# A change to a kernel

A Trainium2 kernel in Tile for eight cores. Each change is traced through the code before it is run; then its result is given, and at the end why.

## The reference

~~~python
import numpy as np
import jax
import jax.numpy as jnp
def _softmax(x, axis=-1):
    return jax.nn.softmax(x, axis=axis)
def _gelu(x):
    return jax.nn.gelu(x, approximate=True)
def _silu(x):
    return jax.nn.silu(x)
def _sigmoid(x):
    return jax.nn.sigmoid(x)
def _layernorm(x, axis=-1, eps=1e-05):
    m = jnp.mean(x, axis=axis, keepdims=True)
    v = jnp.var(x, axis=axis, keepdims=True)
    return (x - m) / jnp.sqrt(v + eps)
def _scatter_add(tgt, idx, src, axis=0):
    return tgt.at[idx].add(src)
def _segment_sum(src, seg, n):
    return jax.ops.segment_sum(src, seg, n)
kernel_name = 'mk_adj_resnorm_d2_adj_r2_9b1f3f'
def setup_float32(seed: int=0):
    np.random.seed(seed)
    _w = jnp.asarray
    def _rec_inputs():
        import jax
        import jax.numpy as jnp
        _gk = jax.random.key(0)
        x = -0.000125 + 0.9999 * jax.random.normal(jax.random.fold_in(_gk, 1), (8, 1024, 256), jnp.float32)
        _a = jax.random.bernoulli(jax.random.fold_in(_gk, 2), 0.0078125, (1024, 1024))
        _af = _a.astype(jnp.float32)
        adj = _af
        return (x, adj)
    x, adj = _rec_inputs()
    def _L0_gnn_setup():
        import jax, jax.numpy as jnp
        import numpy as np
        ALPHA = 0.2
        key = jax.random.key(0)
        k0, k1, k2, k3 = jax.random.split(key, 4)
        B, N, C, F = (64, 512, 256, 256)
        x = jax.random.normal(k0, (B, N, C), dtype=jnp.float32)
        W = jax.random.normal(k1, (C, F), dtype=jnp.float32) * (1.414 / np.sqrt(C + F))
        a = jax.random.normal(k2, (2 * F, 1), dtype=jnp.float32) * (1.414 / np.sqrt(2 * F + 1))
        beta = jnp.ones((1,), dtype=jnp.float32)
        mask = (jax.random.uniform(k3, (N, N)) < 0.3).astype(jnp.float32)
        return {'x': x, 'W': W, 'a': a, 'beta': beta, 'mask': mask}
    _L0_gnn_all = _L0_gnn_setup()
    _L0_gnn_in = {k: v for k, v in _L0_gnn_all.items() if k in ('W', 'a', 'beta')}
    del _L0_gnn_all
    def _L1_gnn_setup():
        import jax, jax.numpy as jnp
        import numpy as np
        B, N, D, T = (64, 128, 256, 3)
        def _lin(v, W, b):
            return jnp.einsum('...i,oi->...o', v, W) + b
        key = jax.random.key(0)
        ks = jax.random.split(key, 12)
        s2 = 1.0 / np.sqrt(2 * D)
        s1 = 1.0 / np.sqrt(D)
        return {'x': jax.random.normal(ks[0], (B, N, D), jnp.float32), 'in_mat': jax.random.uniform(ks[1], (N, N), jnp.float32) / N, 'out_mat': jax.random.uniform(ks[2], (N, N), jnp.float32) / N, 'w3_w': jax.random.normal(ks[3], (D, 2 * D), jnp.float32) * s2, 'w3_b': jnp.zeros((D,), jnp.float32), 'u3_w': jax.random.normal(ks[4], (D, D), jnp.float32) * s1, 'u3_b': jnp.zeros((D,), jnp.float32), 'w4_w': jax.random.normal(ks[5], (D, 2 * D), jnp.float32) * s2, 'w4_b': jnp.zeros((D,), jnp.float32), 'w5_w': jax.random.normal(ks[6], (D, 2 * D), jnp.float32) * s2, 'w5_b': jnp.zeros((D,), jnp.float32), 'u5_w': jax.random.normal(ks[7], (D, D), jnp.float32) * s1, 'u5_b': jnp.zeros((D,), jnp.float32)}
    _L1_gnn_all = _L1_gnn_setup()
    _L1_gnn_in = {k: v for k, v in _L1_gnn_all.items() if k in ('w3_w', 'w3_b', 'u3_w', 'u3_b', 'w4_w', 'w4_b', 'w5_w', 'w5_b', 'u5_w', 'u5_b')}
    del _L1_gnn_all
    return {'x': x, 'adj': adj, 'L0_gnn_W': _L0_gnn_in['W'], 'L0_gnn_a': _L0_gnn_in['a'], 'L0_gnn_beta': _L0_gnn_in['beta'], 'L1_gnn_w3_w': _L1_gnn_in['w3_w'], 'L1_gnn_w3_b': _L1_gnn_in['w3_b'], 'L1_gnn_u3_w': _L1_gnn_in['u3_w'], 'L1_gnn_u3_b': _L1_gnn_in['u3_b'], 'L1_gnn_w4_w': _L1_gnn_in['w4_w'], 'L1_gnn_w4_b': _L1_gnn_in['w4_b'], 'L1_gnn_w5_w': _L1_gnn_in['w5_w'], 'L1_gnn_w5_b': _L1_gnn_in['w5_b'], 'L1_gnn_u5_w': _L1_gnn_in['u5_w'], 'L1_gnn_u5_b': _L1_gnn_in['u5_b']}
def reference_float32(x, adj, L0_gnn_W, L0_gnn_a, L0_gnn_beta, L1_gnn_w3_w, L1_gnn_w3_b, L1_gnn_u3_w, L1_gnn_u3_b, L1_gnn_w4_w, L1_gnn_w4_b, L1_gnn_w5_w, L1_gnn_w5_b, L1_gnn_u5_w, L1_gnn_u5_b):
    import jax
    import jax.numpy as jnp
    def _L0_gnn_ref(x, W, a, beta, mask):
        import jax, jax.numpy as jnp
        import numpy as np
        ALPHA = 0.2
        F_ = W.shape[1]
        h = jnp.einsum('bnc,cf->bnf', x, W)
        a1, a2 = (a[:F_, 0], a[F_:, 0])
        s1 = jnp.einsum('bnf,f->bn', h, a1)
        s2 = jnp.einsum('bnf,f->bn', h, a2)
        e = jax.nn.leaky_relu(s1[:, :, None] + s2[:, None, :], negative_slope=ALPHA)
        e = e * mask[None, :, :]
        att = jax.nn.softmax(e, axis=2)
        h_prime = jnp.einsum('bij,bjf->bif', att, h)
        return jax.nn.elu(h_prime + beta * h)
    def _L1_gnn_ref(x, in_mat, out_mat, w3_w, w3_b, u3_w, u3_b, w4_w, w4_b, w5_w, w5_b, u5_w, u5_b):
        import jax, jax.numpy as jnp
        import numpy as np
        B, N, D, T = (64, 128, 256, 3)
        def _lin(v, W, b):
            return jnp.einsum('...i,oi->...o', v, W) + b
        h = x
        for _ in range(T):
            a_in = jnp.einsum('nm,bmd->bnd', in_mat, h)
            a_out = jnp.einsum('nm,bmd->bnd', out_mat, h)
            av = jnp.concatenate([a_in, a_out], axis=-1)
            z = jax.nn.sigmoid(_lin(av, w3_w, w3_b) + _lin(h, u3_w, u3_b))
            r = jax.nn.sigmoid(_lin(av, w4_w, w4_b) + _lin(h, u3_w, u3_b))
            hv = jnp.tanh(_lin(av, w5_w, w5_b) + _lin(r * h, u5_w, u5_b))
            h = (1.0 - z) * h + z * hv
        return h
    x = _layernorm(x + _L0_gnn_ref(x, L0_gnn_W, L0_gnn_a, L0_gnn_beta, adj), axis=-1)
    x = _layernorm(x + _L1_gnn_ref(x, adj, adj, L1_gnn_w3_w, L1_gnn_w3_b, L1_gnn_u3_w, L1_gnn_u3_b, L1_gnn_w4_w, L1_gnn_w4_b, L1_gnn_w5_w, L1_gnn_w5_b, L1_gnn_u5_w, L1_gnn_u5_b), axis=-1)
    return x
_drawn_inputs = setup_float32
def setup_float32(seed=0):
    import zlib
    import numpy as np
    out = dict(_drawn_inputs(seed))
    spreads = {'L1_gnn_w3_b': (0.0, 0.304),
     'L1_gnn_u3_b': (0.0, 0.285),
     'L1_gnn_w4_b': (0.0, 0.8),
     'L1_gnn_w5_b': (0.0, 0.1),
     'L1_gnn_u5_b': (0.0, 0.1)}
    factors = {'L0_gnn_a': 3.332}
    for name, (base, spread) in spreads.items():
        noise = np.random.default_rng([zlib.crc32(name.encode()), seed]).standard_normal(out[name].shape)
        drawn = base * np.exp(spread * noise) if base else spread * noise
        out[name] = jnp.asarray(drawn.astype(out[name].dtype))
    for name, factor in factors.items():
        out[name] = (out[name] * factor).astype(out[name].dtype)
    return out
def setup_inputs():
    return {k: jnp.asarray(v).astype(jnp.bfloat16) for k, v in setup_float32(0).items()}
def reference(**inputs):
    out = reference_float32(**{k: v.astype(jnp.float32) for k, v in inputs.items()})
    return jax.tree.map(lambda v: v.astype(jnp.bfloat16), out)
~~~

## The kernel

This version passes the check below. Lines that stand in the diff are not repeated here, as marked.

~~~python
from contextlib import ExitStack
import concourse.bass as bass
import concourse.tile as tile
from concourse import mybir
from concourse.kernels.custom_comms.operand import get_peer_info
from concourse.libnrt import ArmIdentity
from concourse.masks import make_identity
F32 = mybir.dt.float32
BF = mybir.dt.bfloat16
HF = mybir.dt.float16
AF = mybir.ActivationFunctionType
OP = mybir.AluOpType
ET = mybir.EngineType
P = 128
N = 1024
D = 256
# ... lines 17 to 23 stand in the diff
    nc = tc.nc
    x = ins["x"][0]
    adj = ins["adj"]
    out = outs[0]
    groups = [list(range(8))]
    with (
        tc.sbuf_pool(name="const", bufs=1) as cst,
        tc.sbuf_pool(name="state", bufs=1) as st,
# ... lines 32 to 71 stand in the diff
        adjT_own = cst.tile([P, T, P], BF, name="adjT_own")
        adjT = cst.tile([P, T, T, P], BF, name="adjT")
        wT = {k: cst.tile([P, 2, D], BF, name="wT_" + k) for k in ("w4", "u3", "d3", "w5", "u5")}
        xT = cst.tile([P, 2, N], BF, name="xT")
        hext = cst.tile([P, T, D], BF, name="hext")
        s1 = cst.tile([P, T], F32, name="s1")
        s1_02 = cst.tile([P, T], F32, name="s1_02")
        s2b08 = cst.tile([P, N], HF, name="s2b08")
        s2b02 = cst.tile([P, N], HF, name="s2b02")
# ... lines 81 to 321 stand in the diff
    def route(a):
        return get_peer_info(a.pa, at[a.logical - a.logical % 8].pa)
    for arm in tc.SwitchCoreId([ET.Pool], n=128):
        rank = arm.logical % 8
        if rank:
            to = route(arm)
            cc.remote_dma(ev[:, rank - 1], og[:], remote_sem=cc.sems[ci], pid=to.peer_pid, routing_id=to.peer_routing_id, dma_engine_mask=to.peer_dma_mask)
        else:
            total = sum(bin(route(at[arm.logical + r]).peer_dma_mask).count("1") for r in range(1, 8))
            cc.wait_entry_barrier(synchronizes=[ev[:]])
            cc.wait_inc(cc.sems[ci], total, acquire=[ev[:]])
def adj_mm(nc, acc, hn, adjT, t, k, c):
    nc.tensor.matmul(acc[k][c][:], hn[:, t, k * P:(k + 1) * P], adjT[:, 4 * c:4 * c + 4, t, :], start=t == 0, stop=t == T - 1)
def evac(nc, aT, acc, c):
    nc.scalar.copy(aT[0][c][:], acc[0][c][:])
    nc.vector.tensor_copy(aT[1][c][:], acc[1][c][:])
def rstd(nc, sm, srcs, ag, nhalf):
    n = len(srcs)
    bn = sm.tile([P, n, 6], F32, tag=f"bn{n}", name="bn")
    for q, src in enumerate(srcs):
        nc.vector.bn_stats(bn[:, q, :], src)
        nc.vector.bn_aggr(ag[:, q, :], bn[:, q, :])
    ve = sm.tile([P, n], F32, tag=f"ve{n}", name="ve")
    nc.gpsimd.tensor_scalar(ve[:], ag[:, :, 1], EPS, None, OP.add)
    rs = sm.tile([P, n], F32, tag=f"rs{n}", name="rs")
    nc.gpsimd.tensor_tensor(rs[:], ve[:], nhalf[:, 0:n], OP.pow)
    return rs
~~~

## The check

Each version is built for the chip and then run in the instruction-level simulator with its race detector on. The run must end, and the outputs must be finite and agree with the reference within bounds. A version can fail by a data race, a semaphore race, a deadlock, NaN or inf, wrong values, a read of memory that it has not written, or a refusal by the build. The simulator fills memory that was never written with NaN and refuses most reads of bytes that still belong to an earlier tile. Tile gives a tile its slot at its first write; tiles of one tag take their slots in the order in which the code first writes them, while other ready work may be reordered; a deadlock over slots is found when the kernel is built. The race detector takes semaphore waits and drains, with what follows from them, as order. Queue order serves between TensorE's matmuls and transposes, except in the row-tile case below; on another engine it does not order a compute instruction's write after an earlier compute instruction's read, whatever the distance. It also counts as data races, when nothing orders them, two engines on one PSUM bank and 32-partition quadrant, reads included; two matmuls from different row tiles of one tiling mode into one bank and quadrant; and two Pool instructions in which different Q7 cores both read or both write the same 16 partitions, the cores being counted from each operand's start partition. A wait on an engine's compute instruction covers its earlier compute instructions. Most reads of SBUF or PSUM bytes last written under another tensor's name are refused, padding included.

## Change 1, to the kernel above

~~~diff
--- before.py
+++ after.py
@@ -17,7 +17,7 @@
 T = 8
 H = 512
 EPS = 1e-5
-LAST_CHUNKS = [(0, 512), (512, 256), (768, 256)]
+LAST_CHUNKS = [(0, 256), (256, 256), (512, 256), (768, 256)]
 def input_shard_spec():
     return {"x": (("core_a", "core_b", "hbm"), None, None)}
 def kernel(tc, ins, outs):
@@ -32,40 +32,52 @@
         tc.sbuf_pool(name="work", bufs=2) as wk,
         tc.sbuf_pool(name="att", bufs=3) as at,
         tc.sbuf_pool(name="small", bufs=6) as sm,
+        tc.psum_pool(name="psb", bufs=2) as psB,
+        tc.psum_pool(name="psa", bufs=1) as psA,
+        tc.manual_schedule(engines={ET.PE, ET.DVE, ET.Activation, ET.Pool, ET.SP}),
+        ExitStack() as stack,
     ):
         x_nat = cst.tile([P, T, D], BF, name="x_nat")
         xr = x.rearrange("(t p) d -> p t d", p=P)
-        wext = cst.tile([P, 2, D + 1], BF, name="wext")
+        w_nat = cst.tile([P, 2, D], BF, name="w_nat")
         arow = cst.tile([P, 512], BF, name="arow")
+        nc.sync.dma_start(out=w_nat[:], in_=ins["L0_gnn_W"].rearrange("(k p) f -> p k f", p=P))
+        nc.sync.dma_start(out=arow[:], in_=ins["L0_gnn_a"].rearrange("f o -> o f").broadcast_to([P, 512]))
         nc.sync.dma_start(out=x_nat[:, 0:4], in_=xr[:, 0:4])
-        nc.scalar.dma_start(out=wext[:, :, 0:D], in_=ins["L0_gnn_W"].rearrange("(k p) f -> p k f", p=P))
-        nc.scalar.dma_start(out=arow[:], in_=ins["L0_gnn_a"].rearrange("f o -> o f").broadcast_to([P, 512]))
         nc.sync.dma_start(out=x_nat[:, 4:8], in_=xr[:, 4:8])
         adj_nat = [cst.tile([P, N], BF, name=f"adj{t}") for t in range(T)]
         nc.sync.dma_start(out=adj_nat[0][:], in_=adj[0:P, :])
+        beta = cst.tile([P, 1], BF, name="beta")
+        nc.sync.dma_start(out=beta[:], in_=ins["L0_gnn_beta"].rearrange("(o f) -> o f", o=1).broadcast_to([P, 1]))
         pid = nc.sync.partition_id()
         adj_own = cst.tile([P, N], BF, name="adj_own")
         nc.sync.dma_start(out=adj_own[:], in_=adj[bass.ds(pid * P, P), :])
-        for t in range(1, T):
-            nc.sync.dma_start(out=adj_nat[t][:], in_=adj[t * P:(t + 1) * P, :])
-        beta = cst.tile([P, 1], BF, name="beta")
-        nc.gpsimd.dma_start(out=beta[:], in_=ins["L0_gnn_beta"].rearrange("(o f) -> o f", o=1).broadcast_to([P, 1]))
-        braw = cst.tile([P, 5, 2], BF, name="braw")
-        for k, nm in enumerate(("L1_gnn_w3_b", "L1_gnn_u3_b", "L1_gnn_w4_b", "L1_gnn_w5_b", "L1_gnn_u5_b")):
-            nc.gpsimd.dma_start(out=braw[:, k, :], in_=ins[nm].rearrange("(o p) -> p o", p=P))
         wraw = {}
         for nm, w in (("L1_gnn_w4_w", 512), ("L1_gnn_u3_w", 256), ("L1_gnn_w5_w", 512), ("L1_gnn_u5_w", 256), ("L1_gnn_w3_w", 512)):
             wraw[nm] = cst.tile([P, 2, w], BF, name="raw_" + nm)
-            nc.sync.dma_start(out=wraw[nm][:], in_=ins[nm].rearrange("(o p) i -> p o i", p=P))
+        def load_adj(*ts):
+            for t in ts:
+                nc.sync.dma_start(out=adj_nat[t][:], in_=adj[t * P:(t + 1) * P, :])
+        def load_w(*nms):
+            for nm in nms:
+                nc.sync.dma_start(out=wraw[nm][:], in_=ins[nm].rearrange("(o p) i -> p o i", p=P))
+        load_adj(1)
+        load_w("L1_gnn_w4_w", "L1_gnn_u3_w")
+        load_adj(2)
+        load_w("L1_gnn_w5_w", "L1_gnn_u5_w", "L1_gnn_w3_w")
+        load_adj(3, 4, 5, 6, 7)
+        braw = cst.tile([P, 5, 2], BF, name="braw")
+        for k, nm in enumerate(("L1_gnn_w3_b", "L1_gnn_u3_b", "L1_gnn_w4_b", "L1_gnn_w5_b", "L1_gnn_u5_b")):
+            nc.sync.dma_start(out=braw[:, k, :], in_=ins[nm].rearrange("(o p) -> p o", p=P))
         ident = cst.tile([P, P], BF, name="ident")
         make_identity(nc, ident[:])
-        nident = cst.tile([P, P], BF, name="nident")
-        nc.vector.tensor_scalar(nident[:], ident[:], -1.0, None, OP.mult)
         warm = cst.tile([P, H], BF, name="warm")
         nc.vector.memset(warm[:], 0.0)
         nhalf = cst.tile([P, 4], F32, name="nhalf")
         nc.vector.memset(nhalf[:], -0.5)
+        nident = cst.tile([P, P], BF, name="nident")
         betaf = cst.tile([P, 1], F32, name="betaf")
+        dgb = cst.tile([P, P], BF, name="dgb")
         bias_r = cst.tile([P, 2], F32, name="bias_r")
         bias_z = cst.tile([P, 2], F32, name="bias_z")
         bias_h = cst.tile([P, 2], F32, name="bias_h")
@@ -81,241 +93,350 @@
         hN = [st.tile([P, T, D], BF, name=f"hN{s}") for s in range(3)]
         hT = [st.tile([P, 2, N], BF, name=f"hT{s}") for s in range(3)]
         every = [st.tile([P, 7, w // P, D], BF, name=f"every{i}") for i, (_, w) in enumerate(LAST_CHUNKS)]
+        wp = psB.tile([P, H], F32, tag="hp", name="wp")
+        for q in range(9):
+            nc.tensor.matmul(wp[:], warm[:, 0:P], warm[:], start=True, stop=True)
+        wa = cst.tile([P, 2, 2], F32, name="wa")
+        wa1 = cst.tile([P, 2], BF, name="wa1")
+        wa2b = cst.tile([P, 2, P], BF, name="wa2b")
+        for a in (1, 0):
+            for k in range(2):
+                scr = wk.tile([P, D], F32, name="scr")
+                nc.vector.tensor_tensor_reduce(scr[:], w_nat[:, k, :], arow[:, a * D:(a + 1) * D], 1.0, 0.0, OP.mult, OP.add, wa[:, k, a:a + 1])
+                if a:
+                    nc.vector.tensor_copy(wa2b[:, k, :], wa[:, k, 1:2].broadcast_to([P, P]))
+        nc.vector.tensor_copy(wa1[:], wa[:, :, 0])
+        for c in range(2):
+            px = psB.tile([P, 2, H], BF, tag="tr", name="px")
+            for k in range(2):
+                for q in range(4):
+                    nc.tensor.transpose(px[:, k, q * P:(q + 1) * P], x_nat[:, 4 * c + q, k * P:(k + 1) * P], ident[:])
+            nc.vector.tensor_copy(xT[:, 0, c * H:(c + 1) * H], px[:, 0, :])
+            nc.scalar.copy(xT[:, 1, c * H:(c + 1) * H], px[:, 1, :])
+        ps1 = psA.tile([P, T], F32, tag="acc11", name="ps1")
+        for c in range(2):
+            cs = slice(c * H, (c + 1) * H)
+            p2 = psB.tile([P, H], F32, tag="hp", name="p2")
+            for k in range(2):
+                nc.tensor.matmul(p2[:], wa2b[:, k, :], xT[:, k, cs], start=k == 0, stop=k == 1)
+            nc.vector.tensor_scalar(s2b08[:, cs], p2[:], 0.8, None, OP.mult)
+            nc.scalar.mul(s2b02[:, cs], p2[:], 0.2)
+            for t in range(4 * c, 4 * c + 4):
+                for k in range(2):
+                    nc.tensor.matmul(ps1[:, t:t + 1], xT[:, k, t * P:(t + 1) * P], wa1[:, k:k + 1], start=k == 0, stop=k == 1)
+        nc.vector.tensor_copy(s1[:], ps1[:])
+        nc.vector.tensor_scalar(s1_02[:], ps1[:], 0.2, None, OP.mult)
+        def x_times_w(i):
+            ph = psA.tile([P, 2, D], F32, tag=f"acc{i % 2}{i // 2 % 2}", name="ph")
+            for q in range(2):
+                for k in range(2):
+                    nc.tensor.matmul(ph[:, q, :], xT[:, k, (2 * i + q) * P:(2 * i + q + 1) * P], w_nat[:, k, :], start=k == 0, stop=k == 1)
+            nc.scalar.copy(hext[:, 2 * i:2 * i + 2, :], ph[:])
+        x_times_w(0)
+        x_times_w(1)
+        pt = psB.tile([P, T, P], BF, tag="tr", name="pt")
+        for mt in range(T):
+            nc.tensor.transpose(pt[:, mt, :], adj_own[:, mt * P:(mt + 1) * P], ident[:])
+        nc.scalar.copy(adjT_own[:], pt[:])
+        agc = ExitStack()
+        cc = agc.enter_context(tc.collective(replica_groups=groups, shared_outs=[adjT[:]], sems=1))
+        (ag_sem,) = cc.sems
+        ag_inc = cc.remote_dma_broadcast_einops(adjT[:], adjT_own[:], remote_sem=ag_sem, repeat="R p t n -> S p R t n")
+        ag_cc = cc
+        x_times_w(2)
+        nc.gpsimd.tensor_copy(betaf[:], beta[:])
+        nc.gpsimd.tensor_scalar(dgb[:], ident[:], betaf[:], None, OP.mult)
+        nc.gpsimd.tensor_scalar(nident[:], ident[:], -1.0, None, OP.mult)
+        spec = {
+            "w4": [("L1_gnn_w4_w", 0, 1), ("L1_gnn_w4_w", 1, 1)],
+            "u3": [("L1_gnn_u3_w", 0, 1)],
+            "w5": [("L1_gnn_w5_w", 0, 1), ("L1_gnn_w5_w", 1, 1)],
+            "u5": [("L1_gnn_u5_w", 0, 1)],
+            "d3": [("L1_gnn_w3_w", 0, 1), ("L1_gnn_w3_w", 1, 1), ("L1_gnn_w4_w", 0, -1), ("L1_gnn_w4_w", 1, -1)],
+        }
+        def weights(key, slot):
+            pw = psA.tile([P, 2, D], F32, tag=slot, name="pw")
+            terms = spec[key]
+            for ik in range(2):
+                for o in range(2):
+                    for q, (nm, half, sg) in enumerate(terms):
+                        nc.tensor.matmul(pw[:, ik, o * P:(o + 1) * P], wraw[nm][:, o, half * D + ik * P:half * D + (ik + 1) * P],
+                                         ident[:] if sg > 0 else nident[:], start=q == 0, stop=q == len(terms) - 1)
+            nc.scalar.copy(wT[key][:], pw[:])
+        es, nmxs, pes, dens, rdgs, peTs, hps, ags, rss, nbs = ({} for _ in range(10))
+        def leaky(t):
+            lk = at.tile([P, N], HF, name="lk")
+            nc.vector.tensor_scalar(lk[:], s2b08[:], s1[:, t:t + 1], s1_02[:, t:t + 1], OP.add, OP.max)
+            nc.vector.tensor_tensor(lk[:], lk[:], s2b02[:], OP.add)
+            es[t] = lk
+        def masked(t):
+            e = at.tile([P, N], F32, name="e", bufs=2)
+            mx = sm.tile([P, 1], F32, name="mx")
+            nc.vector.tensor_tensor_reduce(e[:], es[t][:], adj_nat[t][:], 1.0, -3.0e38, OP.mult, OP.max, mx[:])
+            nmx = sm.tile([P, 1], F32, name="nmx")
+            nc.gpsimd.tensor_scalar(nmx[:], mx[:], -1.0, None, OP.mult)
+            pe = at.tile([P, N], BF, name="pe")
+            den = sm.tile([P, 1], F32, name="den")
+            nc.scalar.activation(pe[:], e[:], AF.Exp, bias=nmx[:], accum_out=den[:])
+            pes[t], dens[t] = pe, den
+        def normaliser(t):
+            rden = sm.tile([P, 1], F32, name="rden")
+            nc.vector.reciprocal(rden[:], dens[t][:])
+            dg = at.tile([P, P], BF, name="dg")
+            nc.vector.tensor_scalar(dg[:], ident[:], rden[:], None, OP.mult)
+            rdgs[t] = dg
+        def turn(t):
+            peT = at.tile([P, T, P], BF, name="peT")
+            for c in range(2):
+                ptr = psB.tile([P, 4, P], F32, tag="tr", name="ptr")
+                for j in range(4):
+                    nc.tensor.matmul(ptr[:, j, :], pes[t][:, (4 * c + j) * P:(4 * c + j + 1) * P], rdgs[t][:], start=True, stop=True)
+                nc.scalar.copy(peT[:, 4 * c:4 * c + 4, :], ptr[:])
+            peTs[t] = peT
+        def attend(t):
+            hp = psB.tile([P, D], F32, tag="hp", name="hp")
+            nc.tensor.matmul(hp[:], dgb[:], hext[:, t, :], start=True, stop=False)
+            for j in range(T):
+                nc.tensor.matmul(hp[:], peTs[t][:, j, :], hext[:, j, :], start=False, stop=j == T - 1)
+            hps[t] = hp
+        def elu_parts(t):
+            m = at.tile([P, D], BF, name="m")
+            nc.scalar.activation(m[:], hps[t][:], AF.Relu, scale=-1.0)
+            ex = at.tile([P, D], BF, name="ex")
+            nc.scalar.activation(ex[:], m[:], AF.Exp, scale=-1.0)
+            rss[t] = (m, ex)
+        def elu_sum(t):
+            hp = hps[t]
+            m, ex = rss[t]
+            for q, src in enumerate((x_nat[:, t, :], m[:], ex[:])):
+                nc.tensor.matmul(hp[:], ident[:], src, start=False, stop=q == 2, skip_group_check=True)
+        def stats(t):
+            ag = sm.tile([P, 1, 2], F32, name="ag")
+            rs = rstd(nc, sm, [hps[t][:]], ag, nhalf)
+            nb = sm.tile([P, 1], F32, name="nb")
+            nc.gpsimd.tensor_scalar(nb[:], ag[:, 0, 0:1], rs[:, 0:1], -1.0, OP.mult, OP.mult)
+            rss[t], nbs[t] = rs, nb
+        def norm(t):
+            nc.scalar.activation(hN[0][:, t, :], hps[t][:], AF.Identity, bias=nbs[t][:], scale=rss[t][:, 0:1])
+        pht = {}
+        def turn_h(t):
+            phT = psB.tile([P, 2, P], BF, tag="tr", name="phT")
+            for k in range(2):
+                nc.tensor.transpose(phT[:, k, :], hN[0][:, t, k * P:(k + 1) * P], ident[:])
+            pht[t] = phT
+        def keep_hT(t):
+            nc.vector.tensor_copy(hT[0][:, :, t * P:(t + 1) * P], pht[t][:])
+        acc = []
+        def first_adj(t):
+            if not acc:
+                acc.extend(new_acc(psA))
+            for k in range(2):
+                for c in range(2):
+                    adj_mm(nc, acc, hN[0], adjT, t, k, c)
+        adj_at = {5: [0], 6: [1], 7: [2], 8: [3], 9: [4, 5], 10: [6, 7]}
+        for t in range(T + 3):
+            if t < T:
+                leaky(t)
+            if 0 <= t - 3:
+                norm(t - 3)
+            if 0 <= t - 2 < T:
+                elu_parts(t - 2)
+            if 0 <= t - 1 < T:
+                normaliser(t - 1)
+                turn(t - 1)
+            if 0 <= t - 3:
+                turn_h(t - 3)
+            if 0 <= t - 2 < T:
+                elu_sum(t - 2)
+            if t < T:
+                masked(t)
+            if t == 0:
+                x_times_w(3)
+                nc.gpsimd.tensor_tensor(bias_z[:], braw[:, 0, :], braw[:, 1, :], OP.add)
+                nc.gpsimd.tensor_tensor(bias_r[:], braw[:, 2, :], braw[:, 1, :], OP.add)
+                nc.gpsimd.tensor_tensor(bias_h[:], braw[:, 3, :], braw[:, 4, :], OP.add)
+            if 0 <= t - 2 < T:
+                stats(t - 2)
+            if 0 <= t - 3:
+                keep_hT(t - 3)
+            if t == 1:
+                weights("w4", "acc00")
+                weights("u3", "acc10")
+            if t == 2:
+                weights("w5", "acc01")
+                weights("u5", "acc11")
+                weights("d3", "acc00")
+            if t == 4:
+                ag_cc.wait_inc(ag_sem, ag_inc, acquire=[adjT[:]])
+                agc.close()
+            for q in adj_at.get(t, ()):
+                first_adj(q)
+            if 0 <= t - 1 < T:
+                attend(t - 1)
+        def new_aT():
+            return [[wk.tile([P, H], BF, tag=f"aT{k}{c}", name=f"aT{k}{c}") for c in range(2)] for k in range(2)]
+        aT = new_aT()
+        for c in range(2):
+            evac(nc, aT, acc, c)
         for ev in every:
             nc.gpsimd.memset(ev[:], 0.0)
-        with tc.psum_pool(name="psb", bufs=2) as psB, tc.psum_pool(name="psa", bufs=1) as psA, tc.manual_schedule(engines={ET.PE}), ExitStack() as stack:
-            wp = psB.tile([P, H], F32, tag="hp", name="wp")
-            for q in range(6):
-                nc.tensor.matmul(wp[:], warm[:, 0:P], warm[:], start=True, stop=True)
-            wa = cst.tile([P, 2, 2], F32, name="wa")
-            wa2b = cst.tile([P, 2, P], BF, name="wa2b")
-            for a in (1, 0):
+        fs = [slice(f * P, (f + 1) * P) for f in range(2)]
+        class Chunk:
+            def __init__(self, s, n0, w, a):
+                self.s, self.n0, self.w, self.a = s, n0, w, a
+                self.ns = slice(n0, n0 + w)
+                self.last = s == 2
+                if self.last:
+                    self.hb = wk.tile([P, 2, w], BF, tag="hb", name="hb")
+                    nc.gpsimd.tensor_tensor(self.hb[:], hT[2][:, :, self.ns], hT[0][:, :, self.ns], OP.add)
+            def tiles(self, nm):
+                w = self.w
+                if self.last:
+                    t = psB.tile([P, 2, w], F32, tag="tr" if nm == "pr" else "hp", name=nm)
+                    return [t[:, f, :] for f in range(2)]
+                return [psB.tile([P, w], F32, tag=("tr", "hp")[f], name=f"{nm}{f}")[:] for f in range(2)]
+            def mm(self, dst, key, src, start, stop, f):
                 for k in range(2):
-                    scr = wk.tile([P, D], F32, name="scr")
-                    nc.vector.tensor_tensor_reduce(scr[:], wext[:, k, 0:D], arow[:, a * D:(a + 1) * D], 1.0, 0.0, OP.mult, OP.add, wa[:, k, a:a + 1])
-                    if a:
-                        nc.vector.tensor_copy(wa2b[:, k, :], wa[:, k, 1:2].broadcast_to([P, P]))
-                    else:
-                        nc.vector.tensor_copy(wext[:, k, D:D + 1], wa[:, k, 0:1])
-            for c in range(2):
-                px = psB.tile([P, 2, H], BF, tag="tr", name="px")
+                    nc.tensor.matmul(dst[f], wT[key][:, k, fs[f]], src[k], start=start and k == 0, stop=stop and k == 1, skip_group_check=True)
+            def u3(self):
+                self.pr = self.tiles("pr")
+                self.h = [hT[self.s][:, k, self.ns] for k in range(2)]
+                for f in range(2):
+                    self.mm(self.pr, "u3", self.h, True, False, f)
+            def reset(self):
+                w = self.w
+                self.r, self.z, self.rh, self.hv, self.zh = (wk.tile([P, 2, w], BF, tag=nm, name=nm) for nm in ("r", "z", "rh", "hv", "zh"))
+                for f in range(2):
+                    self.mm(self.pr, "w4", self.a, False, True, f)
+                    nc.scalar.activation(self.r[:, f, :], self.pr[f], AF.Sigmoid, bias=bias_r[:, f:f + 1])
+                    nc.vector.tensor_tensor(self.rh[:, f, :], self.r[:, f, :], self.h[f], OP.mult)
+                self.ph = self.tiles("ph")
+                for f in range(2):
+                    self.mm(self.ph, "w5", self.a, True, False, f)
+            def update(self):
+                for f in range(2):
+                    self.mm(self.pr, "d3", self.a, False, True, f)
+                    nc.scalar.activation(self.z[:, f, :], self.pr[f], AF.Sigmoid, bias=bias_z[:, f:f + 1])
+                hfull = hT[self.s][:, :, self.ns]
+                base = self.hb[:] if self.last else hfull
+                nc.vector.tensor_tensor(self.zh[:], self.z[:], hfull, OP.mult)
+                nc.vector.tensor_tensor(self.zh[:], base, self.zh[:], OP.subtract)
+            def new_h(self):
+                if self.last:
+                    self.hn = wk.tile([P, 2, self.w], BF, tag="hn", name="hn")[:]
+                else:
+                    self.hn = hT[self.s + 1][:, :, self.ns]
+                for f in range(2):
+                    self.mm(self.ph, "u5", [self.rh[:, k, :] for k in range(2)], False, True, f)
+                    nc.scalar.activation(self.hv[:, f, :], self.ph[f], AF.Tanh, bias=bias_h[:, f:f + 1])
+                    nc.vector.tensor_tensor(self.hv[:, f, :], self.z[:, f, :], self.hv[:, f, :], OP.mult)
+                    nc.vector.tensor_tensor(self.hn[:, f, :], self.hv[:, f, :], self.zh[:, f, :], OP.add)
+            def back(self, pool, tag):
+                nt = self.w // P
+                self.pn = pool.tile([P, nt, D], BF, tag=tag, name="pn")
                 for k in range(2):
-                    for q in range(4):
-                        nc.tensor.transpose(px[:, k, q * P:(q + 1) * P], x_nat[:, 4 * c + q, k * P:(k + 1) * P], ident[:])
-                if c == 0:
-                    nc.vector.tensor_copy(xT[:, :, 0:H], px[:])
-                else:
-                    nc.scalar.copy(xT[:, :, H:N], px[:])
-            for c in range(2):
-                cs = slice(c * H, (c + 1) * H)
-                p2 = psB.tile([P, H], F32, tag="hp", name="p2")
-                for k in range(2):
-                    nc.tensor.matmul(p2[:], wa2b[:, k, :], xT[:, k, cs], start=k == 0, stop=k == 1)
-                nc.vector.tensor_scalar(s2b08[:, cs], p2[:], 0.8, None, OP.mult)
-                nc.scalar.mul(s2b02[:, cs], p2[:], 0.2)
-            def x_times_w(t):
-                ph = psA.tile([P, D + 1], F32, tag=f"acc{t % 2}{t // 2 % 2}", name="ph")
-                for k in range(2):
-                    nc.tensor.matmul(ph[:], xT[:, k, t * P:(t + 1) * P], wext[:, k, :], start=k == 0, stop=k == 1)
-                nc.vector.tensor_copy(s1[:, t:t + 1], ph[:, D:D + 1])
-                nc.vector.tensor_scalar(s1_02[:, t:t + 1], ph[:, D:D + 1], 0.2, None, OP.mult)
-                nc.scalar.copy(hext[:, t, :], ph[:, 0:D])
-            for t in range(T):
-                x_times_w(t)
-            def own_adjacency():
-                pt = psB.tile([P, T, P], BF, tag="tr", name="pt")
-                for mt in range(T):
-                    nc.tensor.transpose(pt[:, mt, :], adj_own[:, mt * P:(mt + 1) * P], ident[:])
-                nc.scalar.copy(adjT_own[:], pt[:])
-                with tc.collective(replica_groups=groups, shared_outs=[adjT[:]], sems=1) as cc:
-                    (rs,) = cc.sems
-                    inc = cc.remote_dma_broadcast_einops(adjT[:], adjT_own[:], remote_sem=rs, repeat="R p t n -> S p R t n")
-                    cc.wait_inc(rs, inc, acquire=[adjT[:]])
-            own_adjacency()
-            nc.gpsimd.tensor_copy(betaf[:], beta[:])
-            nc.gpsimd.tensor_tensor(bias_z[:], braw[:, 0, :], braw[:, 1, :], OP.add)
-            nc.gpsimd.tensor_tensor(bias_r[:], braw[:, 2, :], braw[:, 1, :], OP.add)
-            nc.gpsimd.tensor_tensor(bias_h[:], braw[:, 3, :], braw[:, 4, :], OP.add)
-            spec = {
-                "w4": [("L1_gnn_w4_w", 0, 1), ("L1_gnn_w4_w", 1, 1)],
-                "u3": [("L1_gnn_u3_w", 0, 1)],
-                "w5": [("L1_gnn_w5_w", 0, 1), ("L1_gnn_w5_w", 1, 1)],
-                "u5": [("L1_gnn_u5_w", 0, 1)],
-                "d3": [("L1_gnn_w3_w", 0, 1), ("L1_gnn_w3_w", 1, 1), ("L1_gnn_w4_w", 0, -1), ("L1_gnn_w4_w", 1, -1)],
-            }
-            def weights(key, slot):
-                pw = psA.tile([P, 2, D], F32, tag=slot, name="pw")
-                terms = spec[key]
-                for ik in range(2):
-                    for o in range(2):
-                        for q, (nm, half, sg) in enumerate(terms):
-                            nc.tensor.matmul(pw[:, ik, o * P:(o + 1) * P], wraw[nm][:, o, half * D + ik * P:half * D + (ik + 1) * P],
-                                             ident[:] if sg > 0 else nident[:], start=q == 0, stop=q == len(terms) - 1)
-                nc.scalar.copy(wT[key][:], pw[:])
-            pes, peTs, dens, dgs = {}, {}, {}, {}
-            def scores(t):
-                lk = at.tile([P, N], HF, name="lk")
-                nc.vector.tensor_scalar(lk[:], s2b08[:], s1[:, t:t + 1], s1_02[:, t:t + 1], OP.add, OP.max)
-                nc.vector.tensor_tensor(lk[:], lk[:], s2b02[:], OP.add)
-                e = at.tile([P, N], F32, name="e", bufs=2)
-                mx = sm.tile([P, 1], F32, name="mx")
-                nc.vector.tensor_tensor_reduce(e[:], lk[:], adj_nat[t][:], 1.0, -3.0e38, OP.mult, OP.max, mx[:])
-                nmx = sm.tile([P, 1], F32, name="nmx")
-                nc.gpsimd.tensor_scalar(nmx[:], mx[:], -1.0, None, OP.mult)
-                pe = at.tile([P, N], BF, name="pe")
-                den = sm.tile([P, 1], F32, name="den")
-                nc.scalar.activation(pe[:], e[:], AF.Exp, bias=nmx[:], accum_out=den[:])
-                rden = sm.tile([P, 1], F32, name="rden")
-                nc.vector.reciprocal(rden[:], den[:])
-                dg = at.tile([P, P], BF, name="dg")
-                nc.vector.tensor_scalar(dg[:], ident[:], den[:], betaf[:], OP.mult, OP.mult)
-                pes[t], dens[t], dgs[t] = pe, rden, dg
-            def turn(t):
-                ptr = psB.tile([P, T, P], BF, tag="tr", name="ptr")
-                for j in range(T):
-                    nc.tensor.transpose(ptr[:, j, :], pes[t][:, j * P:(j + 1) * P], ident[:])
-                peT = at.tile([P, T, P], BF, name="peT")
-                nc.scalar.copy(peT[:], ptr[:])
-                peTs[t] = peT
-            def attend(t):
-                hp = psB.tile([P, D], F32, tag="hp", name="hp")
-                nc.tensor.matmul(hp[:], dgs[t][:], hext[:, t, :], start=True, stop=False)
-                for j in range(T):
-                    nc.tensor.matmul(hp[:], peTs[t][:, j, :], hext[:, j, :], start=False, stop=j == T - 1)
-                ex = at.tile([P, D], F32, name="ex")
-                nc.scalar.activation(ex[:], hp[:], AF.Exp, scale=dens[t][:])
-                rx = at.tile([P, D], F32, name="rx")
-                nc.scalar.activation(rx[:], hp[:], AF.Relu, scale=dens[t][:])
-                y = at.tile([P, D], F32, name="y")
-                nc.vector.scalar_tensor_tensor(y[:], ex[:], 1.0, rx[:], OP.min, OP.add)
-                nc.gpsimd.tensor_tensor(y[:], y[:], x_nat[:, t, :], OP.add)
-                ag = sm.tile([P, 1, 2], F32, name="ag")
-                rs = rstd(nc, sm, [y[:]], ag, nhalf)
-                nb = sm.tile([P, 1], F32, name="nb")
-                nc.vector.scalar_tensor_tensor(nb[:], ag[:, 0, 0:1], -1.0, rs[:, 0:1], OP.mult, OP.mult)
-                nc.scalar.activation(hN[0][:, t, :], y[:], AF.Identity, bias=nb[:], scale=rs[:, 0:1])
-            acc = []
-            def first_adj(t):
-                if not acc:
-                    acc.extend([[psA.tile([P, H], F32, tag=f"acc{k}{c}", name=f"acc{k}{c}") for c in range(2)] for k in range(2)])
-                phT = psB.tile([P, 2, P], BF, tag="tr", name="phT")
-                for k in range(2):
-                    nc.tensor.transpose(phT[:, k, :], hN[0][:, t, k * P:(k + 1) * P], ident[:])
-                nc.vector.tensor_copy(hT[0][:, :, t * P:(t + 1) * P], phT[:])
+                    for q in range(nt):
+                        nc.tensor.transpose(self.pn[:, q, k * P:(k + 1) * P], self.hn[:, k, q * P:(q + 1) * P], ident[:])
+                if not self.last:
+                    nc.vector.tensor_copy(hN[self.s + 1][:, self.n0 // P:self.n0 // P + nt, :], self.pn[:])
+            def finish(self, i):
+                nt = self.w // P
+                og = wk.tile([P, nt, D], BF, tag="og", name="og")
+                ag = sm.tile([P, nt, 2], F32, tag="agl", name="agl")
+                rs = rstd(nc, sm, [self.pn[:, q, :] for q in range(nt)], ag, nhalf)
+                self.fin = (i, og, ag, rs)
+            def send(self):
+                i, og, ag, rs = self.fin
+                for q in range(self.w // P):
+                    nc.vector.tensor_scalar(og[:, q, :], self.pn[:, q, :], ag[:, q, 0:1], rs[:, q:q + 1], OP.subtract, OP.mult)
+                gather(tc, nc, cc, i, og, every[i])
+                rows = out[:, self.ns, :].rearrange("b (t p) d -> p b t d", p=P)
+                nc.sync.dma_start(out=rows[:, 0], in_=og[:])
+                for q in range(self.w // P):
+                    nc.sync.dma_start(out=rows[:, 1:8, q], in_=every[i][:, :, q])
+        for s in range(2):
+            c0, c1 = (Chunk(s, c * H, H, [aT[k][c][:] for k in range(2)]) for c in range(2))
+            c0.u3()
+            c0.reset()
+            c0.update()
+            c0.new_h()
+            c1.u3()
+            c1.reset()
+            c1.update()
+            c0.back(psA, "acc10")
+            c1.new_h()
+            if s == 0:
+                acc = new_acc(psA)
+                for t in range(3):
+                    for k in range(2):
+                        for c in range(2):
+                            adj_mm(nc, acc, hN[1], adjT, t, k, c)
+                c1.back(psB, "tr")
                 for k in range(2):
                     for c in range(2):
-                        adj_mm(nc, acc, hN[0], adjT, t, k, c)
-            for t in range(T + 3):
-                if t < T:
-                    scores(t)
-                    turn(t)
-                if t == 1:
-                    for q, key in enumerate(("w4", "u3", "w5", "u5")):
-                        weights(key, f"acc{q % 2}{q // 2}")
-                if t == 2:
-                    weights("d3", "acc00")
-                if 1 <= t <= T:
-                    attend(t - 1)
-                if t >= 3:
-                    first_adj(t - 3)
-            aT = [[wk.tile([P, H], BF, tag=f"aT{k}{c}", name=f"aT{k}{c}") for c in range(2)] for k in range(2)]
-            for c in range(2):
-                evac(nc, aT, acc, c)
-            for s in range(3):
-                last = s == 2
-                cc = None
-                if last:
-                    cc = stack.enter_context(tc.collective(replica_groups=groups, shared_outs=[e[:] for e in every], sems=len(LAST_CHUNKS)))
-                chunks = LAST_CHUNKS if last else [(0, H), (H, H)]
-                pend = []
-                for ci, (n0, w) in enumerate(chunks):
-                    gates(tc, nc, psB, wk, sm, s, ci, n0, w, wT, hT, aT, bias_r, bias_z, bias_h, last, pend,
-                          lambda i, hn: turn_back(tc, nc, psA, wk, sm, s, i, chunks[i], hn, hN, ident, nhalf, last, every, out, cc))
-                if not last:
-                    acc = [[psA.tile([P, H], F32, tag=f"acc{k}{c}", name=f"acc{k}{c}") for c in range(2)] for k in range(2)]
-                    for t in range(4):
+                        adj_mm(nc, acc, hN[1], adjT, 3, k, c)
+                aT = new_aT()
+                for c in range(2):
+                    for t in range(4, 8):
                         for k in range(2):
-                            for c in range(2):
-                                adj_mm(nc, acc, hN[s + 1], adjT, t, k, c)
-                    while pend:
-                        pend.pop(0)(psB, "tr")
-                    aT = [[wk.tile([P, H], BF, tag=f"aT{k}{c}", name=f"aT{k}{c}") for c in range(2)] for k in range(2)]
-                    for c in range(2):
-                        for t in range(4, 8):
-                            for k in range(2):
-                                adj_mm(nc, acc, hN[s + 1], adjT, t, k, c)
-                        evac(nc, aT, acc, c)
-                else:
-                    while pend:
-                        pend.pop(0)(psB, "tr")
-def gates(tc, nc, psB, wk, sm, s, ci, n0, w, wT, hT, aT, bias_r, bias_z, bias_h, last, pend, finish):
-    ns = slice(n0, n0 + w)
-    c, q0 = n0 // H, n0 % H
-    qs = slice(q0, q0 + w)
-    h = hT[s]
-    r = wk.tile([P, 2, w], BF, tag="r", name="r")
-    z = wk.tile([P, 2, w], BF, tag="z", name="z")
-    rh = wk.tile([P, 2, w], BF, tag="rh", name="rh")
-    hv = wk.tile([P, 2, w], BF, tag="hv", name="hv")
-    zh = wk.tile([P, 2, w], BF, tag="zh", name="zh")
-    if last:
-        hb = wk.tile([P, 2, w], BF, tag="hb", name="hb")
-        nc.gpsimd.tensor_tensor(hb[:], h[:, :, ns], hT[0][:, :, ns], OP.add)
-        hn = wk.tile([P, 2, w], BF, tag="hn", name="hn")
-        hn_ap, base = hn, hb
-    else:
-        hn_ap, base = hT[s + 1][:, :, ns], h[:, :, ns]
-    pr = [psB.tile([P, w], F32, tag=("tr", "hp")[f], name=f"pr{f}") for f in range(2)]
-    fs = [slice(f * P, (f + 1) * P) for f in range(2)]
-    for f in range(2):
-        for k in range(2):
-            nc.tensor.matmul(pr[f][:], wT["u3"][:, k, fs[f]], h[:, k, ns], start=k == 0, stop=False)
-    for f in range(2):
-        for k in range(2):
-            nc.tensor.matmul(pr[f][:], wT["w4"][:, k, fs[f]], aT[k][c][:, qs], start=False, stop=k == 1)
-        nc.scalar.activation(r[:, f, :], pr[f][:], AF.Sigmoid, bias=bias_r[:, f:f + 1])
-        nc.vector.tensor_tensor(rh[:, f, :], r[:, f, :], h[:, f, ns], OP.mult)
-    ph = [psB.tile([P, w], F32, tag=("tr", "hp")[f], name=f"ph{f}") for f in range(2)]
-    for f in range(2):
-        for k in range(2):
-            nc.tensor.matmul(ph[f][:], wT["w5"][:, k, fs[f]], aT[k][c][:, qs], start=k == 0, stop=False)
-    for f in range(2):
-        for k in range(2):
-            nc.tensor.matmul(pr[f][:], wT["d3"][:, k, fs[f]], aT[k][c][:, qs], start=False, stop=k == 1, skip_group_check=True)
-        nc.scalar.activation(z[:, f, :], pr[f][:], AF.Sigmoid, bias=bias_z[:, f:f + 1])
-        nc.vector.tensor_tensor(zh[:, f, :], z[:, f, :], h[:, f, ns], OP.mult)
-        nc.vector.tensor_tensor(zh[:, f, :], base[:, f, :], zh[:, f, :], OP.subtract)
-    while pend:
-        pend.pop(0)(None, None)
-    for f in range(2):
-        for k in range(2):
-            nc.tensor.matmul(ph[f][:], wT["u5"][:, k, fs[f]], rh[:, k, :], start=False, stop=k == 1)
-        nc.scalar.activation(hv[:, f, :], ph[f][:], AF.Tanh, bias=bias_h[:, f:f + 1])
-        nc.vector.tensor_tensor(hv[:, f, :], z[:, f, :], hv[:, f, :], OP.mult)
-        nc.vector.tensor_tensor(hn_ap[:, f, :], hv[:, f, :], zh[:, f, :], OP.add)
-    pend.append(lambda pool, tag: finish(ci, hn_ap)(pool, tag))
-def turn_back(tc, nc, psA, wk, sm, s, ci, chunk, hn, hN, ident, nhalf, last, every, out, cc):
-    n0, w = chunk
-    nt = w // P
-    def run(pool, tag):
-        pool, tag = (psA, f"acc1{ci % 2}") if pool is None else (pool, tag)
-        pn = pool.tile([P, nt, D], BF, tag=tag, name="pn")
-        for k in range(2):
-            for q in range(nt):
-                nc.tensor.transpose(pn[:, q, k * P:(k + 1) * P], hn[:, k, q * P:(q + 1) * P], ident[:])
-        if not last:
-            nc.vector.tensor_copy(hN[s + 1][:, n0 // P:n0 // P + nt, :], pn[:])
-            return
-        og = wk.tile([P, nt, D], BF, tag="og", name="og")
-        ag = sm.tile([P, nt, 2], F32, tag="agl", name="agl")
-        rs = rstd(nc, sm, [pn[:, q, :] for q in range(nt)], ag, nhalf)
-        for q in range(nt):
-            nc.vector.tensor_scalar(og[:, q, :], pn[:, q, :], ag[:, q, 0:1], rs[:, q:q + 1], OP.subtract, OP.mult)
-        gather(tc, nc, cc, ci, og, every[ci])
-        for b in range(8):
-            (nc.sync if b % 2 else nc.scalar).dma_start(
-                out=out[b, n0:n0 + w, :].rearrange("(t p) d -> p t d", p=P), in_=og[:] if b == 0 else every[ci][:, b - 1])
-    return run
+                            adj_mm(nc, acc, hN[1], adjT, t, k, c)
+                    evac(nc, aT, acc, c)
+        cc = stack.enter_context(tc.collective(replica_groups=groups, shared_outs=[e[:] for e in every], sems=len(LAST_CHUNKS)))
+        slots = ["acc00", "acc10", "acc01", "acc11"]
+        la, aa, ch = {}, {}, {}
+        def last_adj(j, ts):
+            n0, w = LAST_CHUNKS[j]
+            if j not in la:
+                la[j] = psA.tile([P, 2, w], F32, tag=slots[j % 4], name="la")
+            for k in range(2):
+                for t in ts:
+                    nc.tensor.matmul(la[j][:, k, :], hN[2][:, t, k * P:(k + 1) * P], adjT[:, n0 // P:(n0 + w) // P, t, :],
+                                     start=t == 0, stop=t == T - 1, skip_group_check=True)
+            if T - 1 in ts:
+                a = wk.tile([P, 2, w], BF, tag="la", name="lasb")
+                nc.scalar.copy(a[:, 0, :], la[j][:, 0, :])
+                nc.vector.tensor_copy(a[:, 1, :], la[j][:, 1, :])
+                ch[j] = Chunk(2, n0, w, [a[:, k, :] for k in range(2)])
+        lo, hi = range(4), range(4, 8)
+        last_adj(0, lo)
+        last_adj(1, lo)
+        c1.back(psB, "tr")
+        last_adj(2, lo)
+        last_adj(3, lo)
+        last_adj(0, hi)
+        last_adj(1, hi)
+        ch[0].u3()
+        ch[0].reset()
+        ch[0].update()
+        last_adj(2, hi)
+        ch[0].new_h()
+        ch[1].u3()
+        ch[1].reset()
+        ch[1].update()
+        ch[0].back(psA, slots[0])
+        ch[0].finish(0)
+        last_adj(3, hi)
+        ch[0].send()
+        ch[1].new_h()
+        ch[2].u3()
+        ch[2].reset()
+        ch[2].update()
+        ch[1].back(psA, slots[1])
+        ch[1].finish(1)
+        ch[3].u3()
+        ch[2].new_h()
+        ch[1].send()
+        ch[3].reset()
+        ch[3].update()
+        ch[2].back(psA, slots[2])
+        ch[2].finish(2)
+        ch[3].new_h()
+        ch[2].send()
+        ch[3].back(psA, slots[3])
+        ch[3].finish(3)
+        ch[3].send()
+def new_acc(psA):
+    return [[psA.tile([P, H], F32, tag=f"acc{k}{c}", name=f"acc{k}{c}") for c in range(2)] for k in range(2)]
 def gather(tc, nc, cc, ci, og, ev):
     arms = [ArmIdentity(k, n=128) for k in range(128)]
     at = {a.logical: a for a in arms}
~~~

### Trace

1. Hunks in order.
 - `LAST_CHUNKS` goes from three to four chunks of width 256. This touches `every` (four tiles) and `sems=len(LAST_CHUNKS)`.
 - `psB` (bufs=2) and `psA` (bufs=1) move to the outer block. `manual_schedule` now names PE, DVE, Activation, Pool and SP.
 - Loads move to `nc.sync`. `wext` becomes `w_nat`; `nident` and `dgb` are built on Pool.
 - The prologue uses `ps1` in tag `acc11` and `x_times_w` in pairs. The adjacency collective is opened early and waited at t == 4.
 - Attention: `normaliser` folds 1/den into a diagonal, and `elu_sum` adds three matmuls into `hp`.
 - Gates become class `Chunk`. For the last step `pr` and `ph` are each one `[P, 2, w]` F32 tile.
 - `last_adj` puts both feature halves in one `[P, 2, w]` tile of psA. `every` is memset later, and output DMAs are all on sync.

2. Banks. psB has tags `hp` and `tr` with two slots each, so 4. psA has `acc00`, `acc10`, `acc01`, `acc11` with one each, so 4. The total is 8. `px` is 2*512*2 = 2048 B, `ph` of `x_times_w` 2*256*4 = 2048 B, `la` 2*256*4 = 2048 B. Each is one bank, and nothing exceeds 8.

3. With every engine in written order, does any tile outlive its slot?
 - `hp`: `attend(t-1)` at the end of trip t takes the slot of hp(t-3), whose last reader `norm(t-3)` stands earlier in that trip.
 - `tr`: trip t makes ptr, ptr, phT. In trip t+1 the second ptr takes phT's slot, and `keep_hT(t-3)` already stands at the end of trip t.
 - Last step: `lasb` of j=2 takes the slot of j=0, after `ch[0].update()`; j=3 follows `ch[1].update()`. `hb` has the same placing. `hn` of chunk 2 follows `ch[0].back`. `pr` of chunk 3 takes the slot of pr of chunk 1, finished by `ch[1].update()`.
 - psA: `ps1` is read by DVE before `x_times_w(3)` takes `acc11`; the weights of trips 1 and 2 precede `new_acc` at trip 5.
 Every release lies earlier in the text than the write needing it, so no slot cycle appears.

4. First writers of new names. `nident` is written on Pool before `weights("d3", ...)` in trip 2. `dgb` follows `betaf`, whose source `beta` has its DMA. `hext` 6:8 comes from `x_times_w(3)` in trip 0, before `attend(0)` in trip 1. `hN[2]` tiles 0 to 3 are copied by `c0.back` before `last_adj(0, lo)`; tiles 4 to 7 by `c1.back` before the `hi` calls. `agc` is waited at trip 4 and adjT first read in trip 5. All are covered.

5. Does the attention arithmetic hold? `ptr[j, i] = pe[i, j] * rden[i]`, so `hp` is beta*h + att·h. `m = relu(-y)`, `ex = exp(-m)`, and y + m + ex + x equals x + elu(y) + 1. The constant 1 falls out of the layer norm. `elu_sum` uses `start=False` after a ScalarE read. The Trainium skill's PSUM page allows a synchronised read in mid-group, and says engine accesses leave the written bits alone. Only `dgb` has `start=True` in that bank, so the bits stay set and the sums add. This closes.

6. Two engines read one bank: `nc.scalar.copy(a[:, 0, :], la[j][:, 0, :])` and `nc.vector.tensor_copy(a[:, 1, :], la[j][:, 1, :])`, likewise the two halves of `px`. Are they ordered? Each pair works on one tensor, and Tile serializes two engines on one bank within a tensor. This closes as no collision.

7. Written bits in `last_adj(0, lo)`. The loop is `for k in range(2)` outside `for t in ts`, with `start=t == 0`, both k in one 2 KiB bank (columns 0-255 and 256-511), all four quadrants.
 - k=0, t=0: bits of the bank cleared, columns 0-255 written and their bits set. t=1,2,3 add.
 - k=1, t=0: `start=True` again. The Trainium skill's PSUM page states that first_mm clears the bits of the whole 2 KiB bank on the quadrants written, not only of the written columns. So the bits of columns 0-255 go to 0 while their data stays. Columns 256-511 are then written, and t=1,2,3 add.
 - `last_adj(0, hi)`: k=0, t=4, `start=False`. The bits of columns 0-255 are clear, so the matmul overwrites. The sum over t=0..3 is lost; t=5,6,7 add to t=4 only.
 - k=1, t=4: bits set, so this half is right.
 The same holds for j = 1, 2, 3: `la[j][:, 0, :]` holds half of the adjacency product.

8. Could anything restore those bits between `lo` and `hi`? Between them stand `last_adj` of other j in other psA tags and `c1.back(psB, "tr")`. None writes `la[0]`'s bank. `skip_group_check=True` on the call turns off the group check and does not alter `start`, so no refusal intervenes and the flags run as written.

9. Same question for `Chunk.mm` with `self.last`. `t = psB.tile([P, 2, w], F32, ...)` gives f=0 and f=1 one bank. `u3()`: f=0, k=0 starts and k=1 adds; f=1, k=0 starts and clears f=0's bits. `reset()`: `w4`, f=0, k=0 with start False finds clear bits and overwrites, so the u3·h term is lost from r for features 0-127. d3 then adds to that w4 product, so z lacks it too.
 `ph` repeats this: `w5` with f=0 then f=1, both starting; `u5`, f=0 then overwrites the w5 term. In steps s=0 and 1 each f has its own tile and bank, so those are right.

10. How large is the effect? In the third recurrent step half the features lose u3·h from r and z, and w5·a from hv. The inputs `a[0]` also lack source nodes 0-511. These terms are of the order of the gate arguments themselves, not rounding. The outcome is finite: every overwrite carries a real product, and sigmoid and tanh bound it. The output is layernorm(hT[0] + h3), so the error in h3 stays visible.

11. Remaining places. `gather` uses `cc` rebound to the second collective, with four sems for i = 0..3. Pool on rank 0 waits for chunk i only after its own earlier work, and the senders do not wait on rank 0's later chunks, so no cycle shows. `weights`, `x_times_w` and `ps1` close one group before the next starts in the same bank, so the cleared bits do no harm there.

12. Weighing. Slots, first writes and bank sharing close. The finding of steps 7 and 9 holds on every schedule, since TensorE order is fixed: interleaved groups in one bank both use `start=True`, and the earlier one loses its partial sum with no error raised. The forecast is finite outputs that disagree with the reference.

Verdict before the run: it gives wrong values (chance of passing: 10 in 100).

### Result

The version gave wrong values.

~~~text
AssertionError: relative error 2.999540e-01 > 2e-2
assert 0.2999540130466461 < 0.02
~~~

## Trying a fix

Steps 7 and 9 found this fault. The message's relative error 2.999540e-01, against the bound 2e-2, is the lost sums of `last_adj` and of `Chunk.mm` with `self.last`. Each shared bank needs one start only, on its first matmul: k 0, t 0, or f 0, k 0.

~~~diff
--- before.py
+++ after.py
@@ -298,5 +298,5 @@
             def mm(self, dst, key, src, start, stop, f):
                 for k in range(2):
-                    nc.tensor.matmul(dst[f], wT[key][:, k, fs[f]], src[k], start=start and k == 0, stop=stop and k == 1, skip_group_check=True)
+                    nc.tensor.matmul(dst[f], wT[key][:, k, fs[f]], src[k], start=start and k == 0 and (f == 0 or not self.last), stop=stop and k == 1, skip_group_check=True)
             def u3(self):
                 self.pr = self.tiles("pr")
@@ -392,5 +392,5 @@
                 for t in ts:
                     nc.tensor.matmul(la[j][:, k, :], hN[2][:, t, k * P:(k + 1) * P], adjT[:, n0 // P:(n0 + w) // P, t, :],
-                                     start=t == 0, stop=t == T - 1, skip_group_check=True)
+                                     start=t == 0 and k == 0, stop=t == T - 1, skip_group_check=True)
             if T - 1 in ts:
                 a = wk.tile([P, 2, w], BF, tag="la", name="lasb")
~~~

The first start clears the written bits of the whole bank, so the other half's first matmul overwrites without a start, and later ones add in both halves. TensorE order keeps that sequence. Steps 0 and 1 keep a start per separate bank. No tile, count or dependency changes. The remaining risk is a second numerical fault hidden behind the large error; the elu and gate sums recount correctly, so it weighs little. Chance of passing: 93 in 100.

The patched version passed the check.

The run confirms the two start flags together; the patched version was not run on a chip. The patch cures the fault, since each later half now meets clear bits and overwrites on its opener. It keeps the shared `[P, 2, w]` tiles of the change and adds no tile or wait. The printed code shows no other interleaved groups in one bank.

## Why change 1 failed

The rule is the Trainium skill's, on its PSUM page: a matmul that opens with a start clears the written bits of its whole 2 KiB bank on its quadrants, data untouched, so a half-summed neighbour loses its partial sum at its next matmul. Before the change, separate tiles for each `f` and each `acc[k][c]` gave each of these groups its own bank. A chip would be harmed too: the page measured this loss on trn2, with no error raised.

The trace in hindsight. The forecast was right. Step 7 decided it, and step 9 found the second place; the patched version changes exactly these two. Its pass also settles for the simulator the doubts of steps 3, 4, 6 and 11 on slots, first writes, shared banks and the gather, since the patch leaves those lines alone. Step 11's "Pool on rank 0 waits for chunk i" is false: `cc.wait_inc(cc.sems[ci], total, acquire=[ev[:]])` executes nothing by default and holds no engine; later uses of `ev` on that core wait for the count. In the same way nothing waits at trip 4, where steps 1 and 4 place the adjacency wait: the reads of `adjT`, from trip 5 on, wait for that count, so step 4's finding still holds.

To carry over. When a change packs two accumulation groups into one PSUM bank, list their matmuls in issue order and check that no group opens with a start between another's first and last matmul on the same quadrants.
